# A change to a kernel

A Trainium2 kernel in raw Bass. Each change is traced through the code before it is run; then its result is given, and at the end why.

## The inputs

From the reference program:

~~~python
kernel_name = 'mk_perceiver_d1_seqx_r2_c8b27d'
~~~

The reference program's inputs, by name, type and shape:

~~~text
x: float32 [1, 512, 512]
ctx_1024: float32 [1, 8192, 512]
fside_BxSxS2_0: float32 [1, 512, 8192]
L0_xattn_Wq: float32 [512, 512]
L0_xattn_bq: float32 [512]
L0_xattn_Wk: float32 [512, 512]
L0_xattn_bk: float32 [512]
L0_xattn_Wv: float32 [512, 512]
L0_xattn_bv: float32 [512]
L0_xattn_beta_risk: float32 []
L0_xattn_beta_prio: float32 []
L0_xattn_beta_impl: float32 []
L0_attn_W_qkv: float32 [1536, 512]
L0_attn_b_qkv: float32 [1536]
L0_ffn_gate_w: float32 [8, 512]
L0_ffn_experts_gate_up: float32 [8, 1408, 512]
L0_ffn_experts_down: float32 [8, 512, 704]
L0_ffn_shared_gate_w: float32 [1408, 512]
L0_ffn_shared_up_w: float32 [1408, 512]
L0_ffn_shared_down_w: float32 [512, 1408]
L0_ffn_shared_expert_gate_w: float32 [1, 512]
~~~

## The kernel

This version passes the check below. Parts that the changes do not touch are left out, as marked.

~~~python
import itertools
from contextlib import ExitStack
import concourse.bass as bass
from concourse import mybir
F32 = mybir.dt.float32
F32R = mybir.dt.float32r
ALU = mybir.AluOpType
ACT = mybir.ActivationFunctionType
AX_X = mybir.AxisListType.X
P = 128
D = 512
S = 512
T = 8192
KC = D // P
ST = S // P
CT = T // P
U = 4
E = 8
NI = 704
SH = 11
LEAD = 8
CH = 3
WIDE = (256, 256, 192)
HALF = NI - 5 * P
MORE = 7
NU = E + MORE
RAW = 6
EPS = 1e-5
SCALE = float(D) ** -0.5
NEG = -1.0e30
HL = 3
LATE = 4 * KC
LATE_FROM = 16
EARLY = 48
KEY = 6
GROUP = 4
AHEAD = 2
WARM = 8
WARM3 = (1, 3)
R2 = 4
DOWN = tuple(reversed(range(ST)))
# ... lines 42 to 47 stand in the diff
    with ExitStack() as scope:
        KB = 1024
        base = 16512
        def at(name, shape, dt, kb):
            return nc.alloc_sbuf_tensor_at(name, shape, dt, offset=base + int(kb * KB))
        def sem(name):
            return scope.enter_context(nc.semaphore(name))
        x = at("x", [P, ST, D], F32, 0)
        ident = at("ident", [P, P], F32, 8)
        ones = at("ones", [P, P], F32, 8.5)
        causal = at("causal", [P, P], F32, 9)
        lower = at("lower", [P, E * E], F32, 9.5)
        gate = at("gate", [P, KC, E + 1], F32, 9.75)
        cols = at("cols", [P, 20], F32, 10)
        stats = at("stats", [P, ST, 6], F32, 10.125)
        eps = at("eps", [P, 1], F32, 10.21875)
        mv = at("mv", [P, ST, 2], F32, 10.25)
        std = at("std", [P, ST], F32, 10.3125)
        rstd = at("rstd", [P, ST], F32, 10.34375)
        beta = at("beta", [P, 1], F32, 10.375)
        mcol = at("mcol", [P, ST], F32, 10.40625)
        nbias = at("nbias", [P, ST], F32, 10.4375)
        rowsum = at("rowsum", [P, ST], F32, 10.46875)
        rinv = at("rinv", [P, ST], F32, 10.5)
        betas = at("betas", [P, 3], F32, 10.53125)
        lg = at("lg", [P, ST, E + 1], F32, 10.5625)
# ... lines 74 to 80 stand in the diff
        first_row = at("first_row", [P, E], F32, 11.84375)
        extra_row = at("extra_row", [P, E], F32, 11.875)
        home_s = at("home_s", [P, 1], mybir.dt.int32, 11.90625)
        gate_col = at("gate_col", [P, ST], F32, 10.90625)
        mcol_hi = at("mcol_hi", [P, ST], F32R, 10.9375)
        mcol_lo = at("mcol_lo", [P, ST], F32R, 10.96875)
        qk_hi = at("qk_hi", [P, KC, S], F32R, 12)
        qk_lo = at("qk_lo", [P, KC, S], F32R, 20)
        runmax = at("runmax", [P, S], F32, 28)
        ident_r = at("ident_r", [P, P], F32R, 204)
        shift_b = at("shift_b", [P, S], F32, 28)
        shift_a = at("shift_a", [P, S], F32, 30)
        ring1 = at("ring1", [P, U, 2, D], F32, 32)
        ring2 = at("ring2", [P, R2, 2, D], F32, 48)
        c_hi = at("c_hi", [P, 2, D], F32R, 68)
        c_lo = at("c_lo", [P, 2, D], F32R, 72)
        d_hi = [at(f"d_hi{s}", [P, 2, D], F32R, kb) for s, kb in enumerate((64, 12))]
        d_lo = [at(f"d_lo{s}", [P, 2, D], F32R, kb) for s, kb in enumerate((20, 24))]
        p32 = [at(f"p32{s}", [P, 2, S], F32, kb) for s, kb in enumerate((32, 40))]
        p_hi = [at(f"p_hi{s}", [P, 2, S], F32R, kb) for s, kb in enumerate((36, 44))]
        p_lo = [at(f"p_lo{s}", [P, 2, S], F32R, kb) for s, kb in enumerate((16, 68))]
        expsum = at("expsum", [P, 2, S], F32, 72)
        att = at("att", [P, CT, S], F32, 76)
        factor = at("factor", [P, S], F32, 204)
        wq_hi = at("wq_hi", [P, KC, D], F32R, 76)
        wq_lo = at("wq_lo", [P, KC, D], F32R, 84)
        wk_hi = at("wk_hi", [P, KC, D], F32R, 92)
        wk_lo = at("wk_lo", [P, KC, D], F32R, 100)
# ... lines 109 to 131 left out
        late_l = at("late_l", [P, LATE, D], F32R, 140)
        ln = at("ln", [P, ST, D], F32, 174)
        lnT_hi = at("lnT_hi", [P, KC, S], F32R, 182)
        lnT_lo = at("lnT_lo", [P, KC, S], F32R, 64)
        cT_hi = at("cT_hi", [P, KC, S], F32R, 190)
        cT_lo = at("cT_lo", [P, KC, S], F32R, 56)
        aq_hi = at("aq_hi", [P, KC, S], F32R, 12)
        aq_lo = at("aq_lo", [P, KC, S], F32R, 56)
        ak_hi = at("ak_hi", [P, KC, S], F32R, 20)
        ak_lo = at("ak_lo", [P, KC, S], F32R, 190)
        v32 = at("v32", [P, 2, D], F32, 28)
        v_hi = at("v_hi", [P, ST, D], F32R, 32)
        v_lo = at("v_lo", [P, ST, D], F32R, 48)
        probs = at("probs", [P, ST, S], F32, 40)
        pT_hi = at("pT_hi", [P, ST, S], F32R, 64)
        pT_lo = at("pT_lo", [P, ST, S], F32R, 144)
        bqkv_b = at("bqkv_b", [P, D], F32, 198)
        w_hi = [at(f"w_hi{s}", [P, 3, D], F32R, kb) for s, kb in enumerate((160, 24, 36))]
        w_lo = [at(f"w_lo{s}", [P, 3, D], F32R, kb) for s, kb in enumerate((166, 30, 42))]
        h_hi = at("h_hi", [P, 2, S], F32R, 48)
        h_lo = at("h_lo", [P, 2, S], F32R, 52)
        gated = at("gated", [P, 2, S], F32, 56)
        hid32 = at("hid32", [P, 2, S], F32, 60)
        raw = at("raw", [P, RAW, 3, D], F32, 72)
        raw_u = [at(f"raw_u{c}", [P, KC, 2 * WIDE[c]], F32, kb) for c, kb in enumerate((108, 116, 124))]
        raw_d = [at(f"raw_d{c}", [P, 2, D], F32, kb) for c, kb in enumerate((130, 134, 138))]
        wu_hi = [at(f"wu_hi{c}", [P, KC, 2 * WIDE[c]], F32R, kb) for c, kb in enumerate((142, 64, 102))]
        wu_lo = [at(f"wu_lo{c}", [P, KC, 2 * WIDE[c]], F32R, kb) for c, kb in enumerate((198, 72, 84))]
# ... lines 160 to 166 stand in the diff
        xg_lo = at("xg_lo", [P, KC, P], F32R, 80)
        l_hi = at("l_hi", [P, KC, S], F32R, 182)
        l_lo = at("l_lo", [P, KC, S], F32R, 190)
        gated_e = at("gated_e", [P, CH, 2 * P], F32, 56)
        hid_e = at("hid_e", [P, CH, 2 * P], F32, 60)
        hh_e = at("hh_e", [P, CH, 2 * P], F32R, 48)
        hl_e = at("hl_e", [P, CH, 2 * P], F32R, 52)
        cmp_gt = at("cmp_gt", [P, ST, E * E], F32, 64)
        cmp_ge = at("cmp_ge", [P, ST, E * E], F32, 65)
        slot_row = at("slot_row", [P, P], F32, 68)
        chosen = at("chosen", [P, 2, ST, E], F32, 68.5)
        carried = at("carried", [P, 2, ST, E], F32, 68.75)
        in_extra = at("in_extra", [P, ST, E], F32, 69)
        row_by = at("row_by", [P, ST, E], F32, 69.125)
        which_e = at("which_e", [P, MORE, E], F32, 69.25)
        hot = at("hot", [P, MORE, CH, E], F32, 69.5)
        token_col = at("token_col", [P, ST], F32, 71)
        counts = at("counts", [P, (ST + 1) * E], F32, 151)
        over = at("over", [P, CH, E], F32, 151.1875)
        extra_of = at("extra_of", [P, E], F32, 151.28125)
        extra_from = at("extra_from", [P, E], F32, 151.3125)
        rank_of = at("rank_of", [P, CH, E], F32, 151.34375)
        hot_e = at("hot_e", [P, MORE, E], F32, 151.4375)
        which32 = at("which32", [P, MORE], F32, 151.65625)
        which = at("which", [P, MORE], mybir.dt.int32, 151.6875)
        last_expert = at("last_expert", [P, 1], mybir.dt.int32, 11.625)
        last32 = at("last32", [P, 1], F32, 11.65625)
# ... lines 194 to 201 stand in the diff
        ones16 = at("ones16", [P, P], mybir.dt.bfloat16, 204.25)
        taken16 = at("taken16", [P, ST, E], mybir.dt.bfloat16, 204.5)
        nmr = at("nmr", [P, ST], F32, 204.75)
        blank = at("blank", [P, D // 2], F32, 206)
        ones_r = at("ones_r", [P, P], F32R, 207)
        slots = nc.dram_tensor("slots", (NU * P, ROW), F32, kind="Internal").ap()
        home = nc.dram_tensor("home", (2 * S + 1, D), F32, kind="Internal").ap()
        key_bias_row = nc.dram_tensor("key_bias_row", (1, D), F32, kind="Internal").ap()
        ps = scope.enter_context(nc.psum_tensor("ps", [P, 8, 512], F32))
        def turned_hidden(c):
            return ps[:, 3 + c, 0:2 * P]
        def gate_bank(n):
            return (n + (n >= LEAD)) % 2
        end_bank = (gate_bank(SH - 2), 2 + gate_bank(SH - 2))
        key_loaded = sem("key_loaded")
        weights_loaded = [sem(f"weights_loaded{k}") for k in range(KC)]
        wv_loaded, wqkv_loaded, bqkv_loaded, out_stored = sem("wv_loaded"), sem("wqkv_loaded"), sem("bqkv_loaded"), sem("out_stored")
        x_loaded = [sem(f"x_loaded{st}") for st in range(ST)]
        ring1_full = [sem(f"ring1_full{s}") for s in range(U)]
        ring2_full = [sem(f"ring2_full{s}") for s in range(R2)]
        raw_full = [sem(f"raw_full{s}") for s in range(RAW)]
        pool_step, dve_step = sem("pool_step"), sem("dve_step")
        consts_ready = sem("consts_ready")
        var_ready, std_ready, ln_ready = sem("var_ready"), sem("std_ready"), sem("ln_ready")
        lnT_psum, lnT_ready = sem("lnT_psum"), sem("lnT_ready")
        wqhi_ready, wqlo_ready, wkhi_ready, wklo_ready = sem("wqhi_ready"), sem("wqlo_ready"), sem("wkhi_ready"), sem("wklo_ready")
        lnT_lo_ready, m_psum, mhi_ready, mlo_ready = sem("lnT_lo_ready"), sem("m_psum"), sem("mhi_ready"), sem("mlo_ready")
        bias_terms, bias_parts = sem("bias_terms"), sem("bias_parts")
        query_first_loaded, query_rest_loaded = sem("query_first_loaded"), sem("query_rest_loaded")
        bv_added = sem("bv_added")
        qk_psum, qk_ready = sem("qk_psum"), sem("qk_ready")
        late_hi, late_lo, cT_lo_ready = sem("late_hi"), sem("late_lo"), sem("cT_lo_ready")
        delta_ready, factor_ready = sem("delta_ready"), sem("factor_ready")
        grouped, rescaled, resummed = sem("grouped"), sem("rescaled"), sem("resummed")
        qkhi_ready, late_small = sem("qkhi_ready"), sem("late_small")
        hi1_ready, lo1_ready, s_psum = sem("hi1_ready"), sem("lo1_ready"), sem("s_psum")
        att_ready, max_done = sem("att_ready"), sem("max_done")
        maxT_psum, diag_ready, maxb_psum, shift_ready = sem("maxT_psum"), sem("diag_ready"), sem("maxb_psum"), sem("shift_ready")
        shifted, exp_done, p_hi_ready, p_lo_ready, summed = sem("shifted"), sem("exp_done"), sem("p_hi_ready"), sem("p_lo_ready"), sem("summed")
        hi2_ready, lo2_ready, pv_done = sem("hi2_ready"), sem("lo2_ready"), sem("pv_done")
        sum_psum, cT_even, cT_odd, o_psum = sem("sum_psum"), sem("cT_even"), sem("cT_odd"), sem("o_psum")
        sum_read = sem("sum_read")
        qkv_psum, qk2_ready, v_ready = sem("qkv_psum"), sem("qk2_ready"), sem("v_ready")
        qk2_lo_ready, v_hi_ready, v_lo_ready, pT_lo_ready = sem("qk2_lo_ready"), sem("v_hi_ready"), sem("v_lo_ready"), sem("pT_lo_ready")
        scale_ready, logitT_psum, lgT_ready = sem("scale_ready"), sem("logitT_psum"), sem("lgT_ready")
        sc_psum, nbias_ready, probs_ready, pT_psum, pT_ready, y_psum = sem("sc_psum"), sem("nbias_ready"), sem("probs_ready"), sem("pT_psum"), sem("pT_ready"), sem("y_psum")
        logit_psum, logit_ready, gexp_ready = sem("logit_psum"), sem("logit_ready"), sem("gexp_ready")
# ... lines 249 to 255 stand in the diff
        dn_last_ready = sem("dn_last_ready")
        y_ready, y_stored = sem("y_ready"), sem("y_stored")
        met_loaded = [sem(f"met_loaded{st}") for st in range(ST)]
        turned_psum, xg_hi_ready, xg_lo_ready = sem("turned_psum"), sem("xg_hi_ready"), sem("xg_lo_ready")
        home_ready = sem("home_ready")
        up_psum, silu_e_done, prod_e_done, hT_psum, hh_ready, hl_ready = sem("up_psum"), sem("silu_e_done"), sem("prod_e_done"), sem("hT_psum"), sem("hh_ready"), sem("hl_ready")
        y_psum_e, out_psum, added, met_added = sem("y_psum_e"), sem("out_psum"), sem("added"), sem("met_added")
        down_hi_ready, down_lo_ready = sem("down_hi_ready"), sem("down_lo_ready")
        whi_ready, wlo_ready, g_psum, u_psum = sem("whi_ready"), sem("wlo_ready"), sem("g_psum"), sem("u_psum")
        silu_done, prod_done, h_ready, down_done = sem("silu_done"), sem("prod_done"), sem("h_ready"), sem("down_done")
        def query_high_count(k):
            return k + 2 if k < 2 else 2 * k + 1
        key_half = (slice(0, D // 2), slice(D // 2, D))
        block = scope.enter_context(nc.Block())
        @block.sync
        def _(sp):
            def load_x(st):
                sp.dma_start(x[:, st, :], x_in[st * P:(st + 1) * P, :]).then_inc(x_loaded[st], 16)
            def load_wq(k):
                sp.dma_start(wq[:, k, :], wq_in[:, k, :]).then_inc(weights_loaded[k], 16)
            def load_wk(k):
                sp.dma_start(wk[:, k, :], wk_in[:, k, :]).then_inc(weights_loaded[k], 16)
            sp.dma_start(wk[:, 0, key_half[0]], wk_in[:, 0, key_half[0]]).then_inc(weights_loaded[0], 16)
            sp.dma_start(wq[:, 0, 0:P], wq_in[:, 0, 0:P]).then_inc(query_first_loaded, 16)
            load_wq(1)
            load_x(0)
            load_wq(2)
# ... lines 283 to 297 left out
            def refill1(first, last):
                with sp.Fori(first, last) as g:
# ... lines 300 to 302 left out
                    sp.dma_start(slots[bass.ds(g * P - P, P), :].rearrange("p (h c) -> p h c", h=3),
                                 blank[:, 0:ROW // 3].unsqueeze(1).to_broadcast([P, 3, ROW // 3])).then_inc(cleared, 16)
            assert NU == CT // U - 1
# ... lines 306 to 315 left out
            refill1(4, 8)
            for s in range(R2):
                sp.dma_start(ring2[:, s, :, :], ctx_in[s]).then_inc(ring2_full[s], 16)
                refill1(8 + 2 * s, 10 + 2 * s)
            def refill2(first, last):
                with sp.Fori(first, last) as g:
                    for s in range(R2):
                        sp.wait_ge(lo2_ready, g * R2 + (s - R2 + 1))
                        sp.dma_start(ring2[:, s, :, :], ctx_in[g * R2 + s]).then_inc(ring2_full[s], 16)
            refill2(1, 4)
            sp.wait_ge(exp_done, 6)
            sp.dma_start(late[:, 0:3 * KC, :], wqkv_in.rearrange("p k (j c) -> p (k j) c", c=D)).then_inc(wqkv_loaded, 16)
            sp.wait_ge(exp_done, 8)
            sp.dma_start(late[:, 3 * KC:LATE, :], wv_in).then_inc(wv_loaded, 16)
            refill2(4, CT // 2 // R2)
            sp.wait_ge(late_lo, LATE)
            sp.wait_ge(sum_psum, 1)
            for n in range(RAW):
                sp.dma_start(raw[:, n, :, :], shared_in[n]).then_inc(raw_full[n], 16)
            def load_up(u, expert_, c, first=False):
                if not first:
                    sp.wait_ge(up_lo_ready, u * CH + (c + 1 - CH))
                sp.dma_start(raw_u[c][:, :, :], up_in[expert_ * 2 + c] if c < 2 else up_last_in[expert_]).then_inc(up_full[c], 16)
            def load_down(u, expert_, c, first=False):
                if not first:
                    if c < 2:
                        sp.wait_ge(dn_lo_ready, u * 2 + (c + 1 - 2))
# ... lines 343 to 362 stand in the diff
            sp.wait_ge(qkv_psum, ST + 2 * KC)
            for c in range(CH):
                load_up(0, 0, c, first=True)
            for c in range(CH):
                load_down(0, 0, c, first=True)
            for n in range(RAW, SH):
# ... lines 369 to 378 stand in the diff
                with sp.If(extra > m):
                    before_ = E - 1 if m == 0 else sp.value_load(which[0:1, m - 1:m], min_val=0, max_val=E - 1)
                    load_unit(E + m, sp.value_load(which[0:1, m:m + 1], min_val=0, max_val=E - 1), before_)
            load_down(extra + (E - 1), sp.value_load(last_expert[0:1, 0:1], min_val=0, max_val=E - 1), 2)
            sp.wait_ge(y_stored, (extra + E) * 16)
            for st in range(ST):
                for c in range(2):
                    first_ = 1 + c * S + st * P
                    sp.dma_start(met[:, c, st, :], home[first_:first_ + P, :]).then_inc(met_loaded[st], 16)
            for st in range(0, ST, 2):
                sp.wait_ge(added, ST + st + 1)
                sp.dma_start(out[st * P:(st + 1) * P, :], x[:, st, :]).then_inc(out_stored, 16)
            sp.wait_ge(added, ST + 5)
            sp.dma_start(out[3 * P:S, D // 2:D], x[:, 3, D // 2:D]).then_inc(out_stored, 16)
            sp.wait_ge(out_stored, 16 * (ST + 1))
        @block.gpsimd
        def _(pool):
            steps = [0]
            def step(ins):
                steps[0] += 1
                ins.then_inc(pool_step, 1)
                pool.wait_ge(pool_step, steps[0])
            step(pool.memset(eps[:, :], EPS))
            step(pool.memset(ident[:, :], 0.0))
            step(pool.affine_select(out=ident[:, :], in_=ident[:, :], compare_op=ALU.not_equal, fill=1.0,
                                    base=0, pattern=[[-1, P]], channel_multiplier=1))
            pool.sem_inc(consts_ready, 1)
# ... lines 406 to 415 left out
            pool.tensor_tensor(ident_r[:, :], ident[:, :], ident[:, :], ALU.mult).then_inc(consts_ready, 1)
# ... lines 417 to 435 left out
            with pool.Fori(1, CT // U) as g:
# ... lines 437 to 446 left out
            pool.wait_ge(y_psum, ST)
            pool.iota(slot_row[:, :], pattern=[[1, P]], base=0, channel_multiplier=0,
                      allow_small_or_imprecise_dtypes=True).then_inc(iota_ready, 1)
            pool.iota(token_col[:, :], pattern=[[P, ST]], base=1, channel_multiplier=1,
                      allow_small_or_imprecise_dtypes=True).then_inc(iota_ready, 1)
            def scatter_rows(c, first, last):
                for st in range(first, last):
                    pool.indirect_dma_start(slots, bass.IndirectOffsetOnAxis(row_of[:, c, st:st + 1], 0),
                                            rows_n[:, st, :], None).then_inc(rows_out, 16)
            def down_last_low(u, last=False):
                pool.wait_ge(dn_hi_ready, u * CH + CH)
                if not last:
                    pool.wait_ge(up_lo_ready, u * CH + (CH + 1))
                pool.tensor_tensor(wd_lo[2][:, :, :], raw_d[2][:, :, :], wd_hi[2][:, :, :].bitcast(F32),
                                   ALU.subtract).then_inc(dn_last_ready, 1)
            for n in range(1, LEAD + 1):
                if n == 2:
                    pool.wait_ge(h_ready, 1)
                low_parts(n, n % RAW, n % HL)
                if n == 4:
                    pool.wait_ge(cleared, 16 * NU)
                    pool.wait_ge(rows_ready, 1)
                    scatter_rows(0, 0, 3)
                if n == 5:
                    scatter_rows(0, 3, ST)
                if n == 6:
                    pool.wait_ge(rows_out, 16 * ST)
# ... lines 474 to 503 stand in the diff
            low_parts(LEAD + 1, (LEAD + 1) % RAW, (LEAD + 1) % HL)
            send_home(final)
            low_parts(SH - 1, (SH - 1) % RAW, (SH - 1) % HL)
        @block.scalar
        def _(act):
            act.dma_start(wk[:, 0, key_half[1]], wk_in[:, 0, key_half[1]]).then_inc(weights_loaded[0], 16)
            act.dma_start(wq[:, 0, P:D], wq_in[:, 0, P:D]).then_inc(query_rest_loaded, 16)
            for k in range(1, 3):
                act.dma_start(wk[:, k, :], wk_in[:, k, :]).then_inc(weights_loaded[k], 16)
            def root(n, i, st):
                act.wait_ge(var_ready, (n - 1) * ST + i + 1)
                act.activation(std[:, st:st + 1], mv[:, st, 1:2], ACT.Sqrt, bias=eps[:, :]).then_inc(std_ready, 1)
            def evacuate_lnT(n, i, st, to, bank):
                cut = slice(st * P, (st + 1) * P)
                act.wait_ge(lnT_psum, (n - 1) * ST + i + 1)
                turned = ps[:, bank + st, :].rearrange("p (k c) -> p k c", k=KC)
                act.activation(to[:, :, cut], turned, ACT.Copy).then_inc(lnT_ready, 1)
            def wq_high(k):
                act.wait_ge(weights_loaded[k], 32)
                act.activation(wq_hi[:, k, :], wq[:, k, :], ACT.Copy).then_inc(wqhi_ready, 1)
            def normal(n, i, st):
                act.wait_ge(scale_ready, (n - 1) * ST + i + 1 - (2 if n > 1 else 0) - (1 if n == 3 and i >= 2 else 0))
                to = ln_a[:, st, :] if n == 1 else ln[:, st, :] if n == 2 else rows_n[:, st, 0:D]
                act.activation(to, x[:, st, :], ACT.Identity, scale=rstd[:, st:st + 1],
                               bias=nmr[:, st:st + 1]).then_inc(ln_ready, 1)
            def wk_high(k):
                act.wait_ge(weights_loaded[k], 32)
# ... lines 531 to 535 left out
            act.activation(any_root[:, :], ident[:, 0:1], ACT.Sqrt)
# ... lines 537 to 574 left out
            with act.Fori(1, EARLY // U) as g:
                for s in range(U):
                    ctx_high(g, s)
            def probabilities(g, s):
                act.wait_ge(summed, g * R2 + (s + 1))
                act.wait_ge(shifted, g * R2 + (s + 1))
                act.activation(p32[s % 2][:, :, :], att[:, bass.ds((g * R2 + s) * 2, 2), :], ACT.Exp).then_inc(exp_done, 1)
# ... lines 582 to 626 left out
            with act.Fori(2, LATE_FROM // R2) as g:
# ... lines 628 to 631 left out
            with act.Fori(LATE_FROM // R2, CT // 2 // R2) as g:
# ... lines 633 to 663 left out
            def shared_sides_high(n):
                slot, w = n % RAW, n % HL
                act.wait_ge(down_done, n + (1 - HL + CREDIT))
# ... lines 667 to 671 left out
            def silu(n):
                act.wait_ge(g_psum, n + 1)
                act.wait_ge(prod_done, n + (1 - 2 + CREDIT))
                act.activation(gated[:, n % 2, :], ps[:, gate_bank(n), :], ACT.Silu).then_inc(silu_done, 1)
# ... lines 676 to 692 left out
            def gathered_high(u, bank=6):
                act.wait_ge(turned_psum, u + 1)
                act.activation(xg_hi[:, :, :].rearrange("p k c -> p (k c)"), ps[:, bank, :],
                               ACT.Copy).then_inc(xg_hi_ready, 1)
            def unit(u, first=False, second=False, last=False):
                silu_e(u, 0)
                down_high(u, 1)
                if not first:
                    keep(u - 1, first=second)
                if not last:
                    up_high(u + 1, 0)
                else:
                    shared_sides_high(LEAD + 1)
                    shared_down_high(LEAD + 1)
                silu_e(u, 1)
                hidden_high(u, 0)
                if not first:
                    act.wait_ge(y_psum_e, u * CH)
                down_high(u, 2)
                silu_e(u, 2)
                hidden_high(u, 1)
                if not last:
                    gathered_high(u + 1)
                    up_high(u + 1, 1)
                    hidden_high(u, 2)
                    up_high(u + 1, 2)
                    act.wait_ge(y_psum_e, u * CH + 1)
                    down_high(u + 1, 0)
                else:
                    hidden_high(u, 2)
            shared_sides_high(0)
            shared_down_high(0)
            for n, i in enumerate(DOWN):
# ... lines 726 to 728 left out
            act.activation(std[:, 0:1], ident[:, 0:1], ACT.Sqrt)
# ... lines 730 to 749 left out
            for n in range(LEAD):
                silu(n)
                if n + 2 <= LEAD:
                    shared_sides_high(n + 2)
                    shared_down_high(n + 2)
                if n == LEAD - 4:
                    up_high(0, 0)
                if n == LEAD - 3:
                    act.wait_ge(more_ready, 1)
                    up_high(0, 1)
                if n == LEAD - 2:
                    act.wait_ge(down_lo_ready, RAW)
                    up_high(0, 2)
            act.wait_ge(rows_out, 16 * 2 * ST)
            down_high(0, 0)
            gathered_high(0, bank=gate_bank(LEAD - 2))
            unit(0, first=True)
            unit(1, second=True)
            final = act.value_load(more[0:1, 0:1], min_val=0, max_val=MORE) + (E - 1)
            with act.Fori(2, final) as e:
                unit(e)
            unit(final, last=True)
            shared_sides_high(SH - 1)
            shared_down_high(SH - 1)
            silu(LEAD)
            keep(final)
            for n in range(LEAD + 1, SH):
# ... lines 777 to 782 left out
        def _(pe):
            pe.sem_inc(s_psum, 2)
            pe.sem_inc(pv_done, 2)
            pe.sem_inc(down_done, CREDIT)
            def turn_ln(n, i, st, src, bank):
                pe.wait_ge(ln_ready, (n - 1) * ST + i + 1)
                for k in range(KC):
                    mm = pe.transpose(ps[:, bank + st, k * P:(k + 1) * P], src[:, st, k * P:(k + 1) * P],
                                      ident[:, :])
# ... lines 792 to 906 left out
            def turn_maximum(tiles, bank):
                pe.wait_ge(max_done, tiles + 1)
                for q in range(ST):
                    mm = pe.transpose(ps[:, bank, q * P:(q + 1) * P], runmax[:, q * P:(q + 1) * P], ident[:, :])
# ... lines 911 to 927 left out
            with pe.Fori(1, EARLY // U) as g:
# ... lines 929 to 965 left out
            with pe.Fori(2, CT // 2 // R2 - 1) as g:
# ... lines 967 to 970 left out
            def sum_columns():
                pe.wait_ge(resummed, 2)
                for st in range(ST):
                    mm = pe.transpose(ps[:, 3, st * P:(st + 1) * P], expsum[:, 0, st * P:(st + 1) * P], ident[:, :])
# ... lines 975 to 1021 left out
            def turn_probs(n, i):
                pe.wait_ge(probs_ready, n + 1)
                for k in range(i + 1):
                    mm = pe.transpose(ps[:, i, k * P:(k + 1) * P], probs[:, i, k * P:(k + 1) * P], ident[:, :])
                mm.then_inc(pT_psum, 1)
            for n, i in enumerate(DOWN):
# ... lines 1028 to 1042 left out
            for n, i in enumerate(DOWN):
# ... lines 1044 to 1083 left out
            def turn_logits():
                pe.wait_ge(lgT_ready, 1)
                for st in range(ST):
                    mm = pe.transpose(ps[:, 7, 32 * st:32 * st + 2 * (E + 1)], lgT[0:2 * (E + 1), st * P:(st + 1) * P],
                                      ident[0:2 * (E + 1), 0:2 * (E + 1)])
                mm.then_inc(logit_psum, 1)
            def wait_split(n):
                pe.wait_ge(whi_ready, n + 1)
                pe.wait_ge(wlo_ready, n + 1)
                pe.wait_ge(prod_done, n + (1 - 2 + CREDIT))
# ... lines 1094 to 1096 left out
            def up_shared(n, kept=None):
                wait_split(n)
                side_shared(n, 0, gate_bank(n), g_psum)
                if kept is not None:
                    pe.wait_ge(y_ready, kept + 1)
                side_shared(n, 1, 2 + gate_bank(n), u_psum)
            def down_shared(n):
# ... lines 1104 to 1106 left out
                for st in range(ST if n < SH - 1 else ST - 1):
                    hi, lo = (h[:, n % 2, st * P:(st + 1) * P] for h in (h_hi, h_lo))
                    for a, b in ((hi, w_hi), (hi, w_lo), (lo, w_hi)):
                        mm = pe.matmul(ps[:, 4 + st, :], a, b[n % HL][:, 2, :],
                                       start=(n in (0, LEAD) and a is hi and b is w_hi), stop=False, skip_group_check=True)
                    if n == SH - 1:
                        mm.then_inc(out_psum, 1)
                if n < SH - 1:
                    mm.then_inc(down_done, 1)
            def down_end():
                p, w = (SH - 1) % 2, (SH - 1) % HL
                hi, lo = (h[:, p, (ST - 1) * P:S] for h in (h_hi, h_lo))
                for half, bank in enumerate(end_bank):
                    c = slice(half * D // 2, (half + 1) * D // 2)
                    for i, (a, b) in enumerate(((hi, w_hi), (hi, w_lo), (lo, w_hi))):
                        mm = pe.matmul(ps[:, bank, 0:D // 2], a, b[w][:, 2, c], start=(i == 0), stop=(i == 2))
                    mm.then_inc(out_psum, 1)
            def up(u, c):
                pe.wait_ge(xg_lo_ready, u + 1)
                pe.wait_ge(up_lo_ready, u * CH + (c + 1))
                out_ = ps[:, c % 2, 0:2 * WIDE[c]]
                for k in range(KC):
                    pe.matmul(out_, xg_hi[:, k, :], wu_hi[c][:, k, :], start=(k == 0), stop=False)
                    pe.matmul(out_, xg_hi[:, k, :], wu_lo[c][:, k, :], start=False, stop=False)
                    mm = pe.matmul(out_, xg_lo[:, k, :], wu_hi[c][:, k, :], start=False, stop=(k == KC - 1))
                mm.then_inc(up_psum, 1)
            def turn_hidden(u, c):
                pe.wait_ge(prod_e_done, u * CH + (c + 1))
                for t in range(2):
                    mm = pe.transpose(turned_hidden(c)[:, t * P:(t + 1) * P], hid_e[:, c, t * P:(t + 1) * P],
                                      ident[:, :])
                mm.then_inc(hT_psum, 1)
            def down(u, c):
                pe.wait_ge(hl_ready, u * CH + (c + 1))
                if c < 2:
                    pe.wait_ge(dn_lo_ready, u * 2 + (c + 1))
                else:
                    pe.wait_ge(dn_last_ready, u + 1)
                for t in range(2 if c < 2 else 1):
                    hi, lo = (h[:, c, t * P:(t + 1) * P] for h in (hh_e, hl_e))
                    for i, (a, b) in enumerate(((hi, wd_hi), (hi, wd_lo), (lo, wd_hi))):
                        mm = pe.matmul(ps[:, 2, :], a, b[c][:, t, :], start=(c == 0 and t == 0 and i == 0), stop=False)
                if c == 2:
# ... lines 1150 to 1161 stand in the diff
                if not first:
                    down(u - 1, 2)
# ... lines 1164 to 1170 stand in the diff
                turn_hidden(u, 0)
                up(u, 2)
                turn_hidden(u, 1)
                if not first:
                    pe.wait_ge(y_ready, u)
                down(u, 0)
                turn_hidden(u, 2)
                down(u, 1)
            def count_places():
                pe.wait_ge(taken_ready, 1)
                for st in range(ST):
                    for q in range(st + 1):
                        pe.matmul(ps[:, 5, st * E:(st + 1) * E], before[:, :] if q == st else ones16[:, :],
                                  taken16[:, q, :], start=(q == 0), stop=(q == st))
                for q in range(ST):
                    mm = pe.matmul(ps[:, 5, ST * E:(ST + 1) * E], ones16[:, :], taken16[:, q, :],
                                   start=(q == 0), stop=(q == ST - 1))
                mm.then_inc(place_psum, 1)
            side_ended(0, 0, 0, g_psum)
            turn_logits()
            side_ended(0, 1, 2, u_psum)
            side_ended(1, 0, 1, g_psum)
            count_places()
            side_ended(1, 1, 3, u_psum)
            pe.wait_ge(counts_read, 1)
            for n in range(LEAD):
                if 1 <= n < LEAD - 1:
# ... lines 1198 to 1209 stand in the diff
            side_shared(LEAD, 0, gate_bank(LEAD), g_psum)
            down(final, 2)
            side_shared(LEAD, 1, 2 + gate_bank(LEAD), u_psum)
            for n in range(LEAD, SH):
                if n < SH - 1:
                    up_shared(n + 1, kept=final if n == LEAD else None)
                down_shared(n)
            down_end()
        @block.vector
        def _(dve):
            steps = [0]
            def step(ins):
                steps[0] += 1
                ins.then_inc(dve_step, 1)
                dve.wait_ge(dve_step, steps[0])
            def moments(st):
                step(dve.bn_stats(stats[:, st, :], x[:, st, :]))
                dve.bn_aggr(mv[:, st, :], stats[:, st, :]).then_inc(var_ready, 1)
            step(dve.memset(ones[:, :], 1.0))
            dve.sem_inc(att_ready, SB)
            dve.sem_inc(summed, 2)
            dve.sem_inc(prod_done, CREDIT)
            def low_lnT(n, i, st, hi, lo, bank):
                cut = slice(st * P, (st + 1) * P)
                dve.wait_ge(lnT_ready, (n - 1) * ST + i + 1)
                turned = ps[:, bank + st, :].rearrange("p (k c) -> p k c", k=KC)
                dve.tensor_tensor(lo[:, :, cut], turned, hi[:, :, cut].bitcast(F32),
                                  ALU.subtract).then_inc(lnT_lo_ready, 1)
# ... lines 1238 to 1322 left out
            def diagonal(to, of):
                return dve.tensor_tensor(to[:, :, :], ident[:, :].unsqueeze(1).to_broadcast([P, ST, P]),
# ... lines 1325 to 1330 left out
            def shift_pair(rows, by):
                dve.tensor_tensor(rows, rows, by[:, :].unsqueeze(1).to_broadcast([P, 2, S]),
# ... lines 1333 to 1357 left out
            with dve.Fori(2, KEY) as g:
# ... lines 1359 to 1365 left out
            with dve.Fori(KEY + 1, EARLY // U) as g:
# ... lines 1367 to 1422 left out
            with dve.Fori(2, LATE_FROM // R2) as g:
                for s in range(R2):
                    lows(g, s)
                    shift_pair(att[:, bass.ds((g * R2 + (s + AHEAD)) * 2, 2), :], shift_b)
            with dve.Fori(LATE_FROM // R2, CT // 2 // R2 - 1) as g:
                for s in range(R2):
                    lows(g, s)
                    shift_pair(att[:, bass.ds((g * R2 + (s + AHEAD)) * 2, 2), :], shift_b)
# ... lines 1431 to 1501 left out
            for n, i in enumerate(DOWN):
# ... lines 1503 to 1555 left out
            def hidden(n):
                p = n % 2
                up_ = ps[:, 2 + gate_bank(n), :]
                dve.wait_ge(silu_done, n + 1)
                dve.wait_ge(u_psum, n + 1)
                dve.wait_ge(down_done, n + (1 - 2 + CREDIT))
                h = hid32[:, p, :]
                dve.tensor_tensor(h, gated[:, p, :], up_, ALU.mult).then_inc(prod_done, 1)
                dve.wait_ge(prod_done, n + (1 + CREDIT))
# ... lines 1565 to 1574 left out
            def extra_units():
# ... lines 1576 to 1580 left out
                step(dve.tensor_reduce(most[:, :], extra_of[:, :], AX_X, ALU.add))
# ... lines 1582 to 1585 left out
            def further_units():
                dve.tensor_copy(more[:, :], most[:, :])
# ... lines 1588 to 1598 left out
                dve.tensor_scalar(no_more[:, :], most[:, :], 0.0, float(E - 1), ALU.is_equal, ALU.mult)
                step(dve.tensor_scalar(last_m[:, :], most[:, :], 1.0, None, ALU.subtract))
# ... lines 1601 to 1630 left out
            def up_low_half(u, c, second):
                k = slice(KC // 2, KC) if second else slice(0, KC // 2)
                if not second:
                    dve.wait_ge(up_hi_ready, u * CH + (c + 1))
                ins = dve.tensor_tensor(wu_lo[c][:, k, :], raw_u[c][:, k, :], wu_hi[c][:, k, :].bitcast(F32), ALU.subtract)
                if second:
# ... lines 1637 to 1673 left out
            def unit(u, first=False, last=False):
                if first:
                    dve.wait_ge(down_done, LEAD + CREDIT)
                    for st in (2, 0, 1, 3):
                        add_shared(st)
                product_e(u, 0)
                down_low(u, 1)
                if not last:
                    up_low_half(u + 1, 0, False)
                product_e(u, 1)
                hidden_low(u, 0)
                if not last:
                    up_low_half(u + 1, 0, True)
                product_e(u, 2)
                hidden_low(u, 1)
                if not last:
                    gathered_low(u + 1)
                    up_low_half(u + 1, 1, False)
                    hidden_low(u, 2)
                    up_low_half(u + 1, 1, True)
                    up_low(u + 1, 2)
                    down_low(u + 1, 0)
                else:
                    hidden_low(u, 2)
            for n in range(LEAD):
# ... lines 1699 to 1710 left out
                if n == LEAD - 3:
                    up_low(0, 0)
                if n == LEAD - 2:
                    dve.wait_ge(down_lo_ready, 8)
                    up_low(0, 1)
            gathered_low(0, bank=gate_bank(LEAD - 2))
            dve.wait_ge(down_lo_ready, LEAD + 1)
            up_low(0, 2)
            down_low(0, 0)
            unit(0, first=True)
            final = dve.value_load(more[0:1, 0:1], min_val=0, max_val=MORE) + (E - 1)
            with dve.Fori(1, final) as e:
                unit(e)
            unit(final, last=True)
            hidden(LEAD)
            hidden(LEAD + 1)
# ... lines 1727 to 1730 left out
            dve.wait_ge(down_done, SH - 1 + CREDIT)
# ... lines 1732 to 1736 left out
            for half, bank in enumerate(end_bank):
# ... lines 1738 to 1741 left out
def kernel(x, ctx_1024, fside_BxSxS2_0, L0_xattn_Wq, L0_xattn_bq, L0_xattn_Wk, L0_xattn_bk, L0_xattn_Wv, L0_xattn_bv,
# ... lines 1743 to 1748 left out
    def rows(w):
# ... lines 1750 to 1769 left out
    given = {
# ... lines 1771 to 1773 left out
        "wq_in": rows(L0_xattn_Wq),
        "wk_in": rows(L0_xattn_Wk),
        "wq_t_in": np.asarray(L0_xattn_Wq).T.reshape(P, KC, D),
        "wk_t_in": rows(np.asarray(L0_xattn_Wk).T),
        "bq_in": np.asarray(L0_xattn_bq).reshape(1, D),
        "bk_in": np.asarray(L0_xattn_bk).reshape(1, D),
        "wv_in": rows(np.asarray(L0_xattn_Wv).T),
        "wqkv_in": rows(np.asarray(L0_attn_W_qkv).T),
        "gate_in": rows(np.concatenate([np.asarray(L0_ffn_gate_w), np.asarray(L0_ffn_shared_expert_gate_w)]).T),
# ... lines 1783 to 1801 left out
~~~

## The check

Each version is built for the chip and then run in the instruction-level simulator with its race detector on. The run must end, and the outputs must be finite and agree with the reference within bounds. A version can fail by a data race, a semaphore race, a deadlock, NaN or inf, wrong values, a read of memory that it has not written, or a refusal by the build. The simulator fills memory that was never written with NaN and refuses most reads of bytes that still belong to an earlier tile.

## Change 1, to the kernel above

~~~diff
--- before.py
+++ after.py
@@ -42,6 +42,7 @@
 SB = 4
 CREDIT = 3
 ROW = D + 16
+AHEAD_ROWS = E - 1
 def perceiver_layer(nc, x_in, stream1, ctx_in, wq_in, wk_in, wq_t_in, wk_t_in, bq_in, bk_in, wv_in, wqkv_in, gate_in, shared_in, up_in,
                     up_last_in, down_in,
                     cols_in, bv_in, bqkv_in, betas_in, out):
@@ -74,7 +75,7 @@
         ex = at("ex", [P, ST, E + 1], F32, 10.75)
         wn = at("wn", [P, ST, E], F32, 11)
         rank = at("rank", [P, ST, E], F32, 11.25)
-        home_all = at("home_all", [P, NU], F32, 11.5)
+        home_all = at("home_all", [P, NU, 2], F32, 11.5)
         row32 = at("row32", [P, 2, ST], F32, 11.75)
         row_of = at("row_of", [P, 2, ST], mybir.dt.int32, 11.78125)
         weight_of = at("weight_of", [P, 2, ST], F32, 11.8125)
@@ -160,7 +161,8 @@
         wd_hi = [at(f"wd_hi{c}", [P, 2, D], F32R, kb) for c, kb in enumerate((152, 156, 16))]
         wd_lo = [at(f"wd_lo{c}", [P, 2, D], F32R, kb) for c, kb in enumerate((176, 12, 20))]
         rows_n = at("rows_n", [P, ST, ROW], F32, 151.75)
-        xgn = at("xgn", [P, D + 1], F32, 172)
+        xgn = at("xgn", [P, D], F32, 170)
+        first_rows = [at(f"first_rows{u}", [P, D], F32, kb) for u, kb in enumerate((172, 174, 160, 162, 164, 166, 168))]
         y_out = at("y_out", [P, D], F32, 82)
         met = at("met", [P, 2, ST, D], F32, 108)
         xg_hi = at("xg_hi", [P, KC, P], F32R, 180)
@@ -194,8 +196,8 @@
         last_m = at("last_m", [P, 1], F32, 11.6875)
         no_more = at("no_more", [P, 1], F32, 11.71875)
         last_hot = at("last_hot", [P, MORE], F32, 69.46875)
-        most = at("most", [P, 1], F32, 11.5625)
-        more = at("more", [P, 1], mybir.dt.int32, 11.59375)
+        most = at("most", [P, 1], F32, 11.96875)
+        more = at("more", [P, 1], mybir.dt.int32, 11.9375)
         gate_parts = at("gate_parts", [P, KC, 2 * (E + 1)], F32R, 200)
         lgT = at("lgT", [P, S], F32, 202)
         before = at("before", [P, P], mybir.dt.bfloat16, 204)
@@ -249,7 +251,8 @@
         taken_ready, place_psum, counts_read = sem("taken_ready"), sem("place_psum"), sem("counts_read")
         iota_ready, more_ready = sem("iota_ready"), sem("more_ready")
         cleared, rows_ready, xg_full = sem("cleared"), sem("rows_ready"), sem("xg_full")
-        rows_out, second_homes, home_kept = sem("rows_out"), sem("second_homes"), sem("home_kept")
+        first_full = sem("first_full")
+        rows_out, second_homes, home_full = sem("rows_out"), sem("second_homes"), sem("home_full")
         up_full = [sem(f"up_full{c}") for c in range(CH)]
         dn_full = [sem(f"dn_full{c}") for c in range(CH)]
         up_hi_ready, up_lo_ready, dn_hi_ready, dn_lo_ready = sem("up_hi_ready"), sem("up_lo_ready"), sem("dn_hi_ready"), sem("dn_lo_ready")
@@ -343,20 +346,22 @@
                     else:
                         sp.wait_ge(dn_last_ready, u)
                 sp.dma_start(raw_d[c][:, :, :], down_in[expert_ * CH + c]).then_inc(dn_full[c], 16)
-            def load_rows(u, first=False):
-                if not first:
-                    sp.wait_ge(home_kept, u)
-                    sp.wait_ge(turned_psum, u)
-                sp.dma_start(xgn[:, :], slots[bass.ds(u * P, P), 0:D + 1]).then_inc(xg_full, 16)
-            def load_unit(u, expert_, expert_before, second=False):
-                if not second:
+            def load_rows(u):
+                sp.wait_ge(turned_psum, u)
+                sp.dma_start(xgn[:, :], slots[bass.ds(u * P, P), 0:D]).then_inc(xg_full, 16)
+            def load_first_rows(u):
+                sp.dma_start(first_rows[u][:, :], slots[u * P:(u + 1) * P, 0:D]).then_inc(first_full, 16)
+            def load_unit(u, expert_, expert_before, second=False, rows=True):
+                if rows:
                     load_rows(u)
                 load_up(u, expert_, 0)
                 if not second:
                     load_down(u - 1, expert_before, 2)
                 load_up(u, expert_, 1)
                 if second:
-                    load_rows(u)
+                    sp.wait_ge(down_done, LEAD - 1 + CREDIT)
+                    for early in range(2, AHEAD_ROWS):
+                        load_first_rows(early)
                 load_up(u, expert_, 2)
                 load_down(u, expert_, 0)
                 load_down(u, expert_, 1)
@@ -369,10 +374,13 @@
                 sp.wait_ge(down_lo_ready, n - RAW + 1)
                 sp.dma_start(raw[:, n % RAW, :, :], shared_in[n]).then_inc(raw_full[n % RAW], 16)
             sp.wait_ge(rows_out, 16 * 2 * ST)
-            load_rows(0, first=True)
-            load_unit(1, 1, 0, second=True)
-            with sp.Fori(2, E) as e:
-                load_unit(e, e, e - 1)
+            load_first_rows(0)
+            load_first_rows(1)
+            sp.dma_start(home_all[:, :, :], slots.rearrange("(u p) c -> p u c", p=P)[:, :, D:D + 2]).then_inc(home_full, 16)
+            load_unit(1, 1, 0, second=True, rows=False)
+            with sp.Fori(2, AHEAD_ROWS) as e:
+                load_unit(e, e, e - 1, rows=False)
+            load_unit(E - 1, E - 1, E - 2)
             sp.wait_ge(more_ready, 1)
             extra = sp.value_load(more[0:1, 0:1], min_val=0, max_val=MORE)
             for m in range(MORE):
@@ -474,30 +482,23 @@
                     pool.tensor_scalar(rows_n[:, :, D], rows_n[:, :, D], float(S), None, ALU.add).then_inc(second_homes, 1)
                     pool.wait_ge(second_homes, 1)
                     scatter_rows(1, 0, ST)
-            def keep_home(u):
-                pool.wait_ge(xg_full, u * 16 + 16)
-                pool.tensor_copy(home_all[:, bass.ds(u, 1)], xgn[:, D:D + 1]).then_inc(home_kept, 1)
             def send_home(u, first=False):
                 if not first:
                     pool.wait_ge(y_stored, u * 16)
-                pool.wait_ge(home_kept, u + 1)
-                pool.tensor_copy(home_s[:, :], home_all[:, bass.ds(u, 1)]).then_inc(home_ready, 1)
+                pool.tensor_copy(home_s[:, :], home_all[:, bass.ds(u, 1), 0]).then_inc(home_ready, 1)
                 pool.wait_ge(y_ready, u + 1)
                 pool.wait_ge(home_ready, u + 1)
                 pool.tensor_tensor(blank[:, 0:1], blank[:, 0:1], blank[:, 1:2], ALU.add)
                 pool.indirect_dma_start(home, bass.IndirectOffsetOnAxis(home_s[:, :], 0),
                                         y_out[:, :], None).then_inc(y_stored, 16)
-            keep_home(0)
-            keep_home(1)
             down_last_low(0)
+            pool.wait_ge(home_full, 16)
             pool.wait_ge(more_ready, 1)
             final = pool.value_load(more[0:1, 0:1], min_val=0, max_val=MORE) + (E - 1)
             send_home(0, first=True)
-            keep_home(2)
             down_last_low(1)
             with pool.Fori(2, final) as e:
                 send_home(e - 1)
-                keep_home(e + 1)
                 down_last_low(e)
             send_home(final - 1)
             down_last_low(final, last=True)
@@ -1150,12 +1151,16 @@
                     pe.matmul(ps[:, 2, :], hh_e[:, 2, P:2 * P], wd_hi[2][:, 1, :], start=False, stop=False)
                     mm = pe.matmul(ps[:, 2, :], hh_e[:, 2, P:2 * P], wd_lo[2][:, 1, :], start=False, stop=True)
                 mm.then_inc(y_psum_e, 1)
-            def turn_gathered(u, bank=6):
-                pe.wait_ge(xg_full, u * 16 + 16)
+            def turn_gathered(u, bank=6, ahead=False):
+                if ahead:
+                    pe.wait_ge(first_full, u * 16 + 16)
+                else:
+                    pe.wait_ge(xg_full, u * 16 - 16 * (AHEAD_ROWS - 1))
+                rows = first_rows[u] if ahead else xgn
                 for k in range(KC):
-                    mm = pe.transpose(ps[:, bank, k * P:(k + 1) * P], xgn[:, k * P:(k + 1) * P], ident[:, :])
+                    mm = pe.transpose(ps[:, bank, k * P:(k + 1) * P], rows[:, k * P:(k + 1) * P], ident[:, :])
                 mm.then_inc(turned_psum, 1)
-            def unit(u, first=False, last=False):
+            def unit(u, first=False, last=False, ahead=False):
                 if not first:
                     pe.wait_ge(prod_e_done, u * CH)
                 up(u, 0)
@@ -1164,7 +1169,7 @@
                 if first:
                     pe.wait_ge(added, 1)
                 if not last:
-                    turn_gathered(u + 1)
+                    turn_gathered(u + 1, ahead=ahead)
                 if first:
                     pe.wait_ge(added, ST)
                 up(u, 1)
@@ -1198,12 +1203,14 @@
                     up_shared(n + 1)
                 if n == LEAD - 2:
                     pe.wait_ge(prod_done, LEAD - 1 + CREDIT)
-                    turn_gathered(0, bank=gate_bank(n))
+                    turn_gathered(0, bank=gate_bank(n), ahead=True)
                 down_shared(n)
-            unit(0, first=True)
+            unit(0, first=True, ahead=True)
+            for u in range(1, AHEAD_ROWS - 1):
+                unit(u, ahead=True)
             pe.wait_ge(more_ready, 1)
             final = pe.value_load(more[0:1, 0:1], min_val=0, max_val=MORE) + (E - 1)
-            with pe.Fori(1, final) as e:
+            with pe.Fori(AHEAD_ROWS - 1, final) as e:
                 unit(e)
             unit(final, last=True)
             wait_split(LEAD)
~~~

### Trace

1. The hunks, in order.
 - `AHEAD_ROWS = E - 1` is 7.
 - `home_all` grows from [P, NU] to [P, NU, 2] at 11.5 KB.
 - `xgn` goes from D+1 columns at 172 to D columns at 170. New `first_rows` 0..6 stand at 172, 174, 160, 162, 164, 166, 168.
 - `most` and `more` move to 11.96875 and 11.9375.
 - `first_full` and `home_full` are added; `home_kept` goes.
 - On SP, `load_rows` loses its home wait, `load_first_rows` is new, and `load_unit` gets `rows=` and a burst after a `down_done` wait.
 - The SP main line loads blocks 0 and 1, then all homes, then runs the units.
 - On Pool, `keep_home` goes and `send_home` reads `home_all[..., 0]` after `home_full`.
 - On PE, `turn_gathered` gets `ahead`; units 0..5 are unrolled, then a Fori starts at 6.

2. Small buffers. NU = 8 + 7 = 15, so `home_all` takes 15·2·4 = 120 bytes, from 11776 to 11896. `last_expert` begins at 11.625·1024 = 11904. The old `most` (11840) and `more` (11872) would have overlapped, and they are moved. `home_s` holds 11.90625 to 11.9375, `more` starts at 11.9375, `most` at 11.96875, and 12 KB begins the next buffer. All are disjoint.

3. Large buffers. Each `first_rows` entry takes 512·4 = 2 KB. Entries 2..6 fill 160..170 and `xgn` fills 170..172. `rows_n` takes 4·528·4 = 8448 bytes = 8.25 KB from 151.75, ending at exactly 160. `w_hi[0]` is 160..166 and `w_lo[0]` is 166..172, so blocks 2..6 and `xgn` lie on shared slot 0, used by n = 0, 3, 6, 9. Does the burst overwrite n = 6 too soon? SP first does `sp.wait_ge(down_done, LEAD - 1 + CREDIT)`, which is 10. PE starts with 3, so 10 means downs 0..6 are complete. That wait closes it.

4. Does n = 9 overwrite blocks still unread? In its last unit ACT calls `shared_sides_high(LEAD + 1)`. It called `gathered_high(final)` in the unit before, which waits `turned_psum` at final + 1, so every transpose out of these blocks and `xgn` is complete. The body of `low_parts` is left out, so its own waits on Pool are unseen.

5. Blocks 0 and 1 at 172..176. `ln` starts at 174 and `wd_lo[0]` at 176. `ln` feeds the second normalisation, long before `rows_out` reaches 128, for which SP waits. No printed later user falls in 172..176.

6. Home columns. The source is `slots` columns D and D+1, read after `rows_out` reaches 16·2·4 = 128. The clears write all 3·176 = 528 columns, so column D+1 is written. The destination is [P, 15, 2] with partitions in dim 0, a legal DMA shape. Pool waits `home_full` at 16, one DMA on its own semaphore. `home_all[:, bass.ds(u, 1), 0]` is [P, 1], matching `home_s`. The removed `home_kept` waits guarded the old column copy.

7. Counts on PE. Unit 0 turns block 1; units 1..5 turn blocks 2..6; the Fori starts at 6 and turns block 7 from `xgn`. For u = 7 the wait is 7·16 − 96 = 16, and `load_rows(7)` is the first increment. `load_rows(8)` waits `turned_psum` at 8, after block 7 is turned, so only one `xg_full` DMA is in flight. The final value is at least 7, so the loop runs at least once.

8. Deadlock. SP's new wait for `down_done` 10 stands after `load_up(1, 1, 1)`, which needs `up_lo_ready` 2, given by `up_low(0, 1)` at DVE trip n = 6. The seventh shared down needs `first_full` 16 for `turn_gathered(0)`, issued earlier on SP, and its shared weights, also loaded earlier. `load_up(1, 1, 2)` is not among its needs. No cycle appears in the printed lines.

9. PSUM bank 6. `turn_gathered(u + 1)` follows `up(u, 0)`, which waits `xg_lo_ready` at u + 1, so block u's readers are past. That order is unchanged.

10. `first_full`: does each count name one DMA? SP issues `load_first_rows(0)` and `load_first_rows(1)` back to back, each `.then_inc(first_full, 16)`, with nothing between. PE's first wait is `pe.wait_ge(first_full, u * 16 + 16)` = 16, before it reads `first_rows[0]`. The Trainium skill's DMA page states that a DMA's 16 increments come from engines finishing independently, that completion is not FIFO per issuing engine, and that two DMAs in flight on one semaphore can fill the earlier one's count. Twelve increments from block 0 and four from block 1 make 16 while part of block 0 has not landed.

11. Can another line order the two? Block 1 waits for nothing after block 0; SP only continues. At the wait for 16 both DMAs are outstanding, and neither issue order nor a shared queue orders their completion.

12. The burst repeats it. Five DMAs for blocks 2..6 share `first_full`, and PE waits 48, 64, 80, 96, 112 for them. Only 112 requires all seven. At 48, blocks 3..6 can supply the count for block 2. The wait for 32 has the same doubt: `down_done` 10 follows the wait for 16, not block 1's landing, so burst increments can stand in for block 1's.

13. Does the older code share a counter this way? `x_loaded`, `raw_full` and `ring1_full` have one semaphore per slot, and `query_first_loaded` is kept apart from `query_rest_loaded`. The shared `cleared` is waited for at its total, 16·NU. The old `xg_full` was serialised by `home_kept`, because block 1's load waited for block 0's copy. The change removes that serialisation and puts nothing in its place for `first_full`.

14. Weighing. Space, counts, home columns and slot reuse close. The fault is `first_full`: a wait that increments of different DMAs can meet, first at 16 in `turn_gathered(0, ...)` with blocks 0 and 1 in flight. The missing order is present on every schedule, whereas stale bytes, seen as a data race or wrong values, would only follow from it. The forecast is a semaphore race, met at that wait.

Verdict before the run: it fails with a semaphore race (chance of passing: 13 in 100).

### Result

The version failed with a semaphore race.

~~~text
SemaphoreRace: PE (I-4201) waits for semaphore $209 first_full >= 16, which can be met by SP (I-700) (incremented it to 16) and also by SP (I-701) (incremented it to 32): on hardware the wait may pass after either.
~~~

## Trying a fix

Steps 10 to 12 found it: I-700 and I-701 are the loads of blocks 0 and 1, and either can meet PE's `first_full` >= 16. The waits for blocks 0 and 1 can demand both of their loads, 32, and the waits for blocks 2 to 6 all seven, 112. No further semaphore is then needed.

~~~diff
--- before.py
+++ after.py
@@ -1154,5 +1154,5 @@
             def turn_gathered(u, bank=6, ahead=False):
                 if ahead:
-                    pe.wait_ge(first_full, u * 16 + 16)
+                    pe.wait_ge(first_full, 2 * 16 if u < 2 else AHEAD_ROWS * 16)
                 else:
                     pe.wait_ge(xg_full, u * 16 - 16 * (AHEAD_ROWS - 1))
~~~

PE waits for 32 before down 6, and the burst needs `down_done` 10, which down 6 completes, so burst increments follow both counted loads. Blocks 2 to 6 wait for 112, the total of seven. SP issues all five burst loads without needing unit 1, so no cycle shows. The risk left is a second fault in left-out lines, such as an unseen reader of 172..176 or of shared slot 0. Chance of passing: 85 in 100.

The patched version passed the check.

The run confirms that waits for 32 and 112 pass the simulator's check; the patched version was not run on a chip. It cures the fault. It adds some order that separate semaphores would not: block 0 is not turned before block 1 has landed, nor block 2 before blocks 3 to 6 have. Of the risks the forecast named in left-out lines, none showed in this run. The printed `xg_full` waits need no mending.

## Why change 1 failed

The rule, from the Trainium skill's DMA page: with several DMAs in flight on one semaphore, a count below their total does not show that a given one of them has landed.

Before the change, `load_rows(1)` waited for `home_kept` and `turned_psum` at 1, so block 0 had been copied and turned before block 1 was issued.

A chip could be harmed too: PE could transpose rows of `first_rows[0]` that have not landed.

The trace in hindsight. The forecast was right, and by the right cause. Step 10 decided it. Step 11 overstates once: "At the wait for 16 both DMAs are outstanding". The code shows only that they may be; PE could arrive after both have landed, and the fault is the missing order.

Step 12's counts of 48 to 112 for blocks 2 to 6 recount correctly. Its doubts about 32 and 48 to 96 are the same fault later on. In the patched version the first wait for 32 comes before down 6, hence before the burst is issued, and the waits of 48 to 96 are gone.

The patched version keeps the layout, the `down_done` wait and the `home_all` load, so the doubts in steps 2 to 9 are settled for the simulator. Step 4 left `low_parts` open because its body is left out.

To carry over. When loads that used to wait for one another are issued ahead onto one DMA semaphore, check every wait below the total of the DMAs in flight: give each its own semaphore, wait for the whole total before the first read, or order the later loads after the wait, as the burst is ordered after the wait for 32.
